# A change to a kernel

A Trainium2 kernel in Tile. Each change is traced through the code before it is run; then its result is given, and at the end why.

## The inputs

From the reference program:

~~~python
kernel_name = 'mk_xattn_ffn_d4_seqx_r8_09b288'
~~~

The reference program's inputs, by name, type and shape:

~~~text
x: float32 [4, 256, 256]
ctx_1024: float32 [4, 512, 128]
mask_BxS2_bf1: bool [4, 512]
L0_xattn_Wq: float32 [256, 256]
L0_xattn_bq: float32 [256]
L0_xattn_Wk: float32 [128, 256]
L0_xattn_bk: float32 [256]
L0_xattn_Wv: float32 [128, 256]
L0_xattn_bv: float32 [256]
L0_xattn_Wkv_dca: float32 [128, 512]
L0_xattn_bkv_dca: float32 [512]
L0_xattn_qn_w: float32 [16]
L0_xattn_qn_b: float32 [16]
L0_xattn_kn_w: float32 [16]
L0_xattn_kn_b: float32 [16]
L0_xattn_kn_dca_w: float32 [16]
L0_xattn_kn_dca_b: float32 [16]
L0_xattn_Wo: float32 [256, 256]
L0_xattn_bo: float32 [256]
L0_ffn_w_gate: float32 [256, 1024]
L0_ffn_w_up: float32 [256, 1024]
L0_ffn_w_down: float32 [1024, 256]
L1_xattn_Wq: float32 [256, 2048]
L1_xattn_Wk: float32 [128, 2048]
L1_xattn_Wv: float32 [128, 2048]
L1_xattn_Wo: float32 [2048, 256]
L1_xattn_gq: float32 [128]
L1_xattn_gk: float32 [128]
L1_ffn_in_gamma: float32 [256]
L1_ffn_in_beta: float32 [256]
L1_ffn_agg_w: float32 [256, 256]
L1_ffn_agg_b: float32 [256]
L1_ffn_pn_gamma: float32 [256]
L1_ffn_pn_beta: float32 [256]
L1_ffn_d1_w: float32 [256, 1024]
L1_ffn_d1_b: float32 [1024]
L1_ffn_d2_w: float32 [1024, 256]
L1_ffn_d2_b: float32 [256]
L1_ffn_bc_w: float32 [256, 256]
L1_ffn_bc_b: float32 [256]
L1_ffn_gate_w: float32 [256, 256]
L1_ffn_gate_b: float32 [256]
L1_ffn_out_gamma: float32 [256]
L1_ffn_out_beta: float32 [256]
L2_xattn_Wq: float32 [256, 2048]
L2_xattn_Wk: float32 [128, 1024]
L2_xattn_Wv: float32 [128, 1024]
L2_xattn_Wo: float32 [2048, 256]
L2_ffn_gate_w: float32 [64, 256]
L2_ffn_experts_w1: float32 [64, 176, 256]
L2_ffn_experts_w2: float32 [64, 256, 176]
L2_ffn_shared_gate_up: float32 [704, 256]
L2_ffn_shared_down: float32 [256, 352]
L3_xattn_Wq: float32 [256, 2048]
L3_xattn_Wk: float32 [128, 1024]
L3_xattn_Wv: float32 [128, 1024]
L3_xattn_Wo: float32 [2048, 256]
L3_ffn_gate_w: float32 [256, 32]
L3_ffn_w_gate: float32 [32, 256, 96]
L3_ffn_w_up: float32 [32, 256, 96]
L3_ffn_w_down: float32 [32, 96, 256]
~~~

## The kernel

This version passes the check below. Parts that the changes do not touch are left out, as marked.

~~~python
import math
from contextlib import ExitStack
import concourse.bass as bass
import concourse.tile as tile
from concourse import mybir
from concourse.masks import make_identity, make_upper_triangular
from concourse._compat import with_exitstack
F32 = mybir.dt.float32
U8 = mybir.dt.uint8
AF = mybir.ActivationFunctionType
ALU = mybir.AluOpType
AX = mybir.AxisListType
PSUM = bass.MemoryType.PSUM
DRAM = bass.MemoryType.DRAM
P = 128
B, S, D = 4, 256, 256
T = B * S
NT = T // P
NK = D // P
S2, DC = 512, 128
NKT = S2 // P
H = 16
CH = 512
NCH = T // CH
NEG = -1.0e30
LAYERS = ("a0", "f0", "a1", "f1", "a2", "f2", "a3", "f3")
def row(v, n):
    return v.unsqueeze(0).to_broadcast([n, v.shape[0]])
class Model:
    def __init__(self, ctx: ExitStack, tc: tile.TileContext, aps, out):
        self.tc, self.nc, self.aps, self.out = tc, tc.nc, aps, out
        nc = self.nc
        pool = lambda name, bufs, **kw: ctx.enter_context(tc.tile_pool(name=name, bufs=bufs, **kw))
        self.const = pool("const", 1)
        self.weights = pool("weights", 3)
        self.stats = pool("stats", 4)
        self.acts = pool("acts", 4)
        self.psum = pool("psum", 4, space=PSUM)
        self.dram = pool("dram", 1, space=DRAM)
        self.n_copies = 0
        self.ident = self.const.tile([P, P], F32, name="ident")
        make_identity(nc, self.ident)
        self.half = self.const.tile([P, H], F32, name="half")
        nc.gpsimd.memset(self.half, -0.5)
        self.x = []
        for i in range(NT):
            x = self.const.tile([P, D], F32, name=f"x{i}")
            nc.sync.dma_start(x, aps["x"][i * P : (i + 1) * P, :])
            self.x.append(x)
        self.ctxT = self.const.tile([P, B, S2], F32, name="ctxT")
        nc.sync.dma_start(self.ctxT, aps["ctxT"].rearrange("d (b s) -> d b s", b=B))
        self.ctx = self.const.tile([P, B, NKT, DC], F32, name="ctx")
        for b in range(B):
            self.transposed(self.ctx[:, b], [self.ctxT[:, b, kt * P : (kt + 1) * P] for kt in range(NKT)], f"ctx_{b}")
    def work(self, name):
        return self.psum.tile([P, 512], F32, tag="work", name=name)
    def held(self, name):
        return self.psum.tile([P, 512], F32, tag="held", name=name)
    def w8(self, shape, name):
        return self.weights.tile(shape, F32, tag="w8", name=name)
    def load(self, t, src):
        self.nc.sync.dma_start(t, src)
        return t
    def copy(self, out, in_):
        self.n_copies += 1
        if self.n_copies % 2:
            self.nc.scalar.copy(out, in_)
        else:
            self.nc.vector.tensor_copy(out, in_)
    def matmuls(self, out, pairs):
        last = len(pairs) - 1
        for n, (lhsT, rhs) in enumerate(pairs):
            self.nc.tensor.matmul(out, lhsT, rhs, start=n == 0, stop=n == last)
    def rsqrt(self, out, var, scale, eps, name):
        n = var.shape[-1]
        p = var.shape[0]
        t = self.stats.tile([P, H], F32, tag="rs", name=f"rs_{name}")
        self.nc.vector.tensor_scalar(t[:p, :n], var, scale, eps, ALU.mult, ALU.add)
        self.nc.gpsimd.tensor_tensor(out, t[:p, :n], self.half[:p, :n], ALU.pow)
    def normalize(self, out, x, eps, name):
        nc, p = self.nc, x.shape[0]
        st = self.stats.tile([P, 6], F32, tag="bn", name=f"bn_{name}")
        mv = self.stats.tile([P, 2], F32, tag="mv", name=f"mv_{name}")
        r = self.stats.tile([P, 1], F32, tag="rstd", name=f"rstd_{name}")
        nc.vector.bn_stats(st[:p], x)
        nc.vector.bn_aggr(mv[:p], st[:p])
        self.rsqrt(r[:p], mv[:p, 1:2], 1.0, eps, name)
        nc.vector.tensor_scalar(out, x, mv[:p, 0:1], r[:p], ALU.subtract, ALU.mult)
    def transposed(self, out, blocks, name):
        ps = self.held(f"tp_{name}")
        w = blocks[0].shape[0]
        for n, block in enumerate(blocks):
            self.nc.tensor.transpose(ps[:, n * w : (n + 1) * w], block, self.ident[:w, :w])
        self.copy(out, ps[:, : len(blocks) * w].rearrange("p (n w) -> p n w", w=w))
    def normed(self, tag, keep=None):
        xnT = []
        for c in range(NCH):
            xT = self.acts.tile([P, NK, CH], F32, tag="xnT", name=f"xnT_{tag}_{c}", bufs=2)
            for i in range(CH // P):
                n = c * (CH // P) + i
                if keep is None:
                    xn = self.acts.tile([P, D], F32, tag="xn", name=f"xn_{tag}_{n}", bufs=3)
                else:
                    xn = keep.tile([P, D], F32, tag="xn_kept", name=f"xn_{tag}_{n}", bufs=NT)
                    self.kept.append(xn)
                self.normalize(xn, self.x[n], 1e-5, f"{tag}_{n}")
                self.transposed(
                    xT[:, :, i * P : (i + 1) * P],
                    [xn[:, k * P : (k + 1) * P] for k in range(NK)],
                    f"{tag}_{n}",
                )
            xnT.append(xT)
        return xnT
    def tokens(self, xnT, k, at, n):
        c, at = divmod(at, CH)
        return xnT[c][:, k, at : at + n]
    def add_to_x(self, i, ps):
        self.nc.vector.tensor_tensor(self.x[i], self.x[i], ps, ALU.add)
    def a0(self):
        nc, aps, tc = self.nc, self.aps, self.tc
        HD, DCA = 16, 16
        MAIN = S2 - DCA
        G = 4
        NG = H // G
        SCALE = HD**-0.5
        EPS = 1e-6
        with tc.tile_pool(name="a0c", bufs=1) as cp, tc.tile_pool(name="a0", bufs=2) as p:
            wq = self.load(cp.tile([P, NK, D], F32, name="a0wq"), aps["L0_xattn_Wq"].rearrange("(k p) n -> p k n", p=P))
            wkv = cp.tile([P, 2, D], F32, name="a0wkv")
            nc.sync.dma_start(wkv[:, 0, :], aps["L0_xattn_Wk"])
            nc.sync.dma_start(wkv[:, 1, :], aps["L0_xattn_Wv"])
            wdca = cp.tile([P, H, 2, HD], F32, name="a0wdca")
# ... lines 133 to 135 left out
            wo = cp.tile([P, NG, D], F32, name="a0wo")
            nc.gpsimd.memset(wo, 0.0)
            wo_src = aps["L0_xattn_Wo"].rearrange("(g j d) n -> j d g n", g=NG, j=G)
            for j in range(G):
                nc.sync.dma_start(wo[32 * j : 32 * j + HD], wo_src[j])
            bq = self.load(cp.tile([P, D], F32, name="bq"), row(aps["L0_xattn_bq"], P))
            bo = self.load(cp.tile([P, D], F32, name="bo"), row(aps["L0_xattn_bo"], P))
            bkv = cp.tile([P, 2, D], F32, name="bkv")
# ... lines 144 to 146 left out
            bkv3 = cp.tile([P, H, 2, HD], F32, name="bkv3")
# ... lines 148 to 156 left out
            affine = cp.tile([P, 6], F32, name="affine")
# ... lines 158 to 161 left out
            q_affine = cp.tile([P, 2], F32, name="q_affine")
            nc.vector.tensor_scalar_mul(q_affine, affine[:, 0:2], SCALE)
            ctx3 = cp.tile([P, 2, B, P], F32, name="ctx3")
# ... lines 165 to 167 left out
            def head_norm(out, t, name):
                mean = p.tile([P, H], F32, tag="hmean", name=f"hm_{name}")
                nc.vector.tensor_reduce(mean, t, AX.X, ALU.add)
                nc.vector.tensor_scalar_mul(mean, mean, 1.0 / HD)
                cen = p.tile([P, H, HD], F32, tag="hcen", name=f"hc_{name}")
                nc.vector.tensor_tensor(cen, t, mean.unsqueeze(2).to_broadcast([P, H, HD]), ALU.subtract)
                sq = p.tile([P, H, HD], F32, tag="hsq", name=f"hs_{name}")
                nc.scalar.activation(sq, cen, AF.Square)
                var = p.tile([P, H], F32, tag="hvar", name=f"hv_{name}")
                nc.vector.tensor_reduce(var, sq, AX.X, ALU.add)
                r = p.tile([P, H], F32, tag="hr", name=f"hr_{name}")
                self.rsqrt(r, var, 1.0 / HD, EPS, name)
                nc.vector.tensor_tensor(out, cen, r.unsqueeze(2).to_broadcast([P, H, HD]), ALU.mult)
            def to_heads(pad, name):
                ps = self.held(f"th_{name}")
                flat = pad.rearrange("p h d -> p (h d)")
                for g in range(NG):
                    nc.tensor.transpose(ps[:, g * P : (g + 1) * P], flat[:, g * P : (g + 1) * P], self.ident)
                return ps.rearrange("p (g t) -> p g t", t=P)
            pads = []
            for n in range(3):
                pad = cp.tile([P, H, 2 * HD], F32, name=f"pad{n}")
# ... lines 190 to 193 left out
            for n in range(2):
                v = cp.tile([P, NKT, H, 2 * HD], F32, name=f"vpad{n}")
# ... lines 196 to 198 left out
            def prepare(b):
                nonlocal n_pads
                qT = p.tile([P, NG, S], F32, tag="qT", name=f"qT_{b}")
                for i in range(S // P):
# ... lines 203 to 205 left out
                    t = p.tile([P, D], F32, tag="q", name=f"q_{name}")
# ... lines 207 to 214 left out
                kT = p.tile([P, NG, S2], F32, tag="kT", name=f"kT_{b}")
                v = vs[b % 2]
                for kt in range(NKT):
# ... lines 218 to 226 left out
                    kv = p.tile([P, H, 2, HD], F32, tag="kv", name=f"kv_{name}")
# ... lines 228 to 245 left out
            def scores(b, h, i, qT, kT):
                g, r = h // G, slice(32 * (h % G), 32 * (h % G) + HD)
                name = f"a0_{b}_{h}_{i}"
                ps = self.work(f"sc_{name}")
                self.matmuls(ps, [(qT[r, g, i * P : (i + 1) * P], kT[r, g, :])])
                return self.softmax(p, ps, name, [(0, MAIN), (MAIN, S2)])
            prepared = prepare(0)
            for b in range(B):
                qT, kT, v = prepared
                cT = p.tile([P, NG, S], F32, tag="cT", name=f"cT_{b}", bufs=1)
                units = [(h, i) for h in range(H) for i in range(S // P)]
                weights, pending = {}, []
                def finish(h, i, pr):
                    if i == 0:
                        weights[h] = p.tile([P, NKT, S], F32, tag="PT", name=f"PT_{b}_{h}")
                    self.transposed(
                        weights[h][:, :, i * P : (i + 1) * P],
                        [pr[:, kt * P : (kt + 1) * P] for kt in range(NKT)], f"a0p_{b}_{h}_{i}",
                    )
                    if i == S // P - 1:
                        g, j = divmod(h, G)
                        if j == 0:
                            weights["out"] = self.held(f"pv_a0_{b}_{g}")
                        po = weights["out"]
                        self.matmuls(
                            po[32 * j : 32 * j + 32, :S], [(v[:, kt, h, :], weights[h][:, kt, :]) for kt in range(NKT)]
                        )
                        if j == G - 1:
                            self.copy(cT[:, g, :], po[:, :S])
# ... lines 275 to 288 left out
    def softmax(self, p, ps, name, parts, mask=None, valid=None):
        nc = self.nc
        pr = p.tile([P, S2], F32, tag="probs", name=f"pr_{name}", bufs=4)
        st = self.stats.tile([P, 3, len(parts)], F32, tag=f"sm{len(parts)}", name=f"sm_{name}")
# ... lines 293 to 308 left out
    def attend(self, p, tag, b, heads, share, qT, kT, v, outT, mask=None, valid=None):
        NI = S // P
        pending, weights = [], {}
        def finish(n, h, i, pr):
            m = n % share
            if m == 0 and i == 0:
                weights[0] = p.tile([P, NKT, share * S], F32, tag="PT", name=f"PT_{tag}_{b}_{h}")
            wT, at = weights[0], m * S + i * P
            self.transposed(
                wT[:, :, at : at + P], [pr[:, kt * P : (kt + 1) * P] for kt in range(NKT)], f"{tag}p_{b}_{h}_{i}"
            )
            if m == share - 1 and i == NI - 1:
                po = self.held(f"pv_{tag}_{b}_{h}")
                self.matmuls(po[:, : share * S], [(v(h, kt), wT[:, kt, :]) for kt in range(NKT)])
                self.copy(
                    outT[:, h + 1 - share : h + 1, :], po[:, : share * S].rearrange("p (h t) -> p h t", h=share)
                )
# ... lines 326 to 332 left out
        for unit in pending:
            finish(*unit)
    def project_out(self, tag, b, outT, wo):
        for i in range(S // P):
            ps = self.work(f"o_{tag}_{b}_{i}")
            self.matmuls(ps[:, :D], [(outT[:, h, i * P : (i + 1) * P], wo[:, h, :]) for h in range(H)])
            self.add_to_x(b * (S // P) + i, ps[:, :D])
    def f0(self):
        nc, aps, tc = self.nc, self.aps, self.tc
        I = 1024
        NI = I // P
        Q = I // 4
# ... lines 345 to 347 left out
        with tc.tile_pool(name="f0", bufs=2) as p:
            xnT = self.normed("f0")
            def hidden(i):
                h = p.tile([P, I], F32, tag="h", name=f"h_{i}")
                for n in range(I // 512):
# ... lines 353 to 356 left out
                    g = p.tile([P, 512], F32, tag="g", name=f"gs_{i}_{n}")
                    nc.scalar.activation(g, pg, AF.Silu)
                    nc.vector.tensor_tensor(h[:, cols], pu, g, ALU.mult)
                mag = p.tile([P, I], F32, tag="mag", name=f"mag_{i}")
# ... lines 361 to 363 left out
                for m in range(3):
                    c = p.tile([P, 3 - m, Q], F32, tag=f"c{m}", name=f"c{m}_{i}")
# ... lines 366 to 368 left out
                total = p.tile([P, 4, Q], F32, tag="total", name=f"tot_{i}")
# ... lines 370 to 384 left out
            def down(i, h):
                hT = p.tile([P, NI, P], F32, tag="hT", name=f"hT_{i}")
                for n in range(0, NI, 4):
                    self.transposed(
                        hT[:, n : n + 4, :], [h[:, m * P : (m + 1) * P] for m in range(n, n + 4)], f"f0_{i}_{n}"
                    )
                ps = self.held(f"d_{i}")
                self.matmuls(ps[:, :D], [(hT[:, n, :], wd[:, n, :]) for n in range(NI)])
                self.add_to_x(i, ps[:, :D])
            before = None
            for i in range(NT):
                h = hidden(i)
                if before is not None:
                    down(i - 1, before)
                before = h
            down(NT - 1, before)
    def a1(self):
        nc, aps, tc = self.nc, self.aps, self.tc
        HD = 128
        HG = 4
        EPS = 1e-5
        wk, wv = self.w8([P, H * HD], "a1wk"), self.w8([P, H * HD], "a1wv")
        self.load(wk, aps["L1_xattn_Wk"])
        self.load(wv, aps["L1_xattn_Wv"])
        with tc.tile_pool(name="a1c", bufs=1) as cp, tc.tile_pool(name="a1", bufs=2) as p:
            wq = cp.tile([P, NK, H * HD], F32, name="a1wq")
            self.load(wq, aps["L1_xattn_Wq"].rearrange("(k p) n -> p k n", p=P))
            wo = self.load(cp.tile([P, H, D], F32, name="a1wo"), aps["L1_xattn_Wo"].rearrange("(h p) n -> p h n", p=P))
            g = cp.tile([P, 2], F32, name="gqk")
            nc.sync.dma_start(g[:, 0:1], aps["L1_xattn_gq"].unsqueeze(1))
            nc.sync.dma_start(g[:, 1:2], aps["L1_xattn_gk"].unsqueeze(1))
            nc.vector.tensor_scalar_mul(g[:, 0:1], g[:, 0:1], 1.0 / math.sqrt(HD))
            xnT = self.normed("a1")
            def head_rms(ps, outT, gain, name):
                sq = p.tile([P, HG * HD], F32, tag="sq", name=f"sq_{name}")
                nc.scalar.activation(sq, ps, AF.Square)
                ss = self.stats.tile([P, HG], F32, tag="ss", name=f"ss_{name}")
                nc.vector.tensor_reduce(ss, sq.rearrange("p (h d) -> p h d", h=HG), AX.X, ALU.add)
                r = self.stats.tile([P, HG], F32, tag="rr", name=f"rr_{name}")
                self.rsqrt(r, ss, 1.0 / HD, EPS, name)
                n = p.tile([P, HG, HD], F32, tag="nrm", name=f"nrm_{name}")
                nc.vector.tensor_tensor(
                    n, ps.rearrange("p (h d) -> p h d", h=HG), r.unsqueeze(2).to_broadcast([P, HG, HD]), ALU.mult
                )
                pt = self.held(f"t_{name}")
                for h in range(HG):
                    nc.tensor.transpose(pt[:, h * P : (h + 1) * P], n[:, h, :], self.ident)
                nc.scalar.mul(outT, pt.rearrange("p (h t) -> p h t", h=HG), gain)
            def prepare(b, hg):
                cols = slice(hg * HG * HD, (hg + 1) * HG * HD)
                qT = p.tile([P, HG, S], F32, tag="qT", name=f"qT1_{b}_{hg}")
                kT = p.tile([P, HG, S2], F32, tag="kT", name=f"kT1_{b}_{hg}")
                v = p.tile([P, NKT, HG * HD], F32, tag="v", name=f"v1_{b}_{hg}")
                for i in range(S // P):
                    name = f"a1q_{b}_{hg}_{i}"
                    ps = self.work(f"ps_{name}")
                    self.matmuls(ps, [(self.tokens(xnT, k, b * S + i * P, P), wq[:, k, cols]) for k in range(NK)])
                    head_rms(ps, qT[:, :, i * P : (i + 1) * P], g[:, 0:1], name)
                for kt in range(NKT):
                    name = f"a1k_{b}_{hg}_{kt}"
                    at = slice(kt * P, (kt + 1) * P)
                    ps = self.work(f"ps_{name}")
                    self.matmuls(ps, [(self.ctxT[:, b, at], wk[:, cols])])
                    head_rms(ps, kT[:, :, at], g[:, 1:2], name)
                    pv = self.work(f"pv_{name}")
                    self.matmuls(pv, [(self.ctxT[:, b, at], wv[:, cols])])
                    self.copy(v[:, kt, :], pv)
                return qT, kT, v
            groups = [(b, hg) for b in range(B) for hg in range(H // HG)]
            prepared = prepare(*groups[0])
            for n, (b, hg) in enumerate(groups):
# ... lines 456 to 458 left out
                if hg == 0:
                    outT = p.tile([P, H, S], F32, tag="outT", name=f"outT1_{b}", bufs=1)
                h0 = hg * HG
                self.attend(
                    p, "a1", b, range(h0, h0 + HG), 1,
                    lambda h: qT[:, h - h0, :], lambda h: kT[:, h - h0, :],
                    lambda h, kt: v[:, kt, (h - h0) * HD : (h - h0 + 1) * HD], outT,
                )
                if hg == H // HG - 1:
                    self.project_out("a1", b, outT, wo)
    def weight_products(self, tag, layer, wqk, wvo):
        nc, aps, tc = self.nc, self.aps, self.tc
        HD, KV = 128, 8
        SHARE = H // KV
        with tc.tile_pool(name=f"{tag}st", bufs=2) as st:
            for name, half in (("k", 0), ("v", 1)):
                w = self.load(st.tile([P, KV * HD], F32, tag="w", name=f"{tag}w{name}"), aps[f"{layer}_xattn_W{name}"])
                wT = st.tile([P, KV, DC], F32, tag="wT", name=f"{tag}w{name}T")
                for n in range(0, KV, 4):
                    self.transposed(wT[:, n : n + 4, :], [w[:, m * HD : (m + 1) * HD] for m in range(n, n + 4)],
                                    f"{tag}w{name}_{n}")
                if half == 0:
                    wq_src = aps[f"{layer}_xattn_Wq"].rearrange("(k p) n -> p k n", p=P)
                    for hk in range(0, KV, 2):
                        wq = self.load(st.tile([P, NK, 2 * SHARE * HD], F32, tag="wq", name=f"{tag}wq_{hk}"),
                                       wq_src[:, :, hk * SHARE * HD : (hk + 2) * SHARE * HD])
                        wqT = st.tile([P, NK, 2 * SHARE, P], F32, tag="wqT", name=f"{tag}wqT_{hk}")
                        for k in range(NK):
                            self.transposed(wqT[:, k], [wq[:, k, m * HD : (m + 1) * HD] for m in range(2 * SHARE)],
                                            f"{tag}wq_{hk}_{k}")
                            ps = self.work(f"{tag}wqk_{hk}_{k}")
                            for m in range(2 * SHARE):
                                self.matmuls(ps[:, m * DC : (m + 1) * DC], [(wqT[:, k, m, :], wT[:, hk + m // SHARE, :])])
                            nc.scalar.mul(
                                wqk[:, k, hk * SHARE : (hk + 2) * SHARE, :],
                                ps.rearrange("p (h d) -> p h d", d=DC), 1.0 / math.sqrt(HD),
                            )
                else:
                    wo_src = aps[f"{layer}_xattn_Wo"].rearrange("(h p) n -> p h n", p=P)
                    for hk in range(0, KV, 2):
                        wo = self.load(st.tile([P, 2 * SHARE, D], F32, tag="wo", name=f"{tag}wo_{hk}"),
                                       wo_src[:, hk * SHARE : (hk + 2) * SHARE, :])
                        for m in range(2):
                            h0 = (hk + m) * SHARE
                            ps = self.work(f"{tag}wvo_{hk}_{m}")
                            self.matmuls(ps, [(wT[:, hk + m, :], wo[:, m * SHARE : (m + 1) * SHARE, :])])
                            self.copy(wvo[:, h0 : h0 + SHARE, :], ps.rearrange("p (h n) -> p h n", n=D))
    def gqa(self, tag, layer):
        nc, aps, tc = self.nc, self.aps, self.tc
        NI = S // P
        with tc.tile_pool(name=f"{tag}w", bufs=1) as wp, ExitStack() as later:
            wqk = wp.tile([P, NK, H, DC], F32, name=f"{tag}wqk")
            wvo = wp.tile([P, H, D], F32, name=f"{tag}wvo")
            self.weight_products(tag, layer, wqk, wvo)
            p = later.enter_context(tc.tile_pool(name=tag, bufs=2))
            xnT = self.normed(tag)
            def masks(b):
                m8 = p.tile([P, S2], U8, tag="m8", name=f"m8_{tag}_{b}")
                nc.sync.dma_start(m8, aps["mask"][b : b + 1, :].to_broadcast([P, S2]))
                mask = p.tile([P, S2], F32, tag="mask", name=f"mask_{tag}_{b}")
                nc.vector.tensor_copy(mask, m8)
                valid = p.tile([P, 1], F32, tag="valid", name=f"valid_{tag}_{b}")
                nc.vector.tensor_reduce(valid, mask, AX.X, ALU.max)
                nc.vector.tensor_scalar(mask, mask, 1.0, -NEG, ALU.subtract, ALU.mult)
                return mask, valid
            def queries(b, h):
                ps = self.work(f"q_{tag}_{b}_{h}")
                for m in range(2):
                    self.matmuls(
                        ps[:, m * S : (m + 1) * S],
                        [(wqk[:, k, h + m, :], self.tokens(xnT, k, b * S, S)) for k in range(NK)],
                    )
                qT = p.tile([P, 2, S], F32, tag="qT", name=f"qT_{tag}_{b}_{h}", bufs=3)
                nc.scalar.copy(qT, ps.rearrange("p (m t) -> p m t", m=2))
                return qT
            def probabilities(b, h, i, qT, mask):
                name = f"{tag}_{b}_{h}_{i}"
                ps = self.work(f"sc_{name}")
                self.matmuls(ps, [(qT[:, h % 2, i * P : (i + 1) * P], self.ctxT[:, b, :])])
                pr = p.tile([P, S2], F32, tag="probs", name=f"pr_{name}", bufs=6)
                st = self.stats.tile([P, 2], F32, tag="sm_g", name=f"sm_{name}", bufs=6)
                nc.vector.tensor_tensor_reduce(pr, ps, mask, -1.0, -3 * NEG, ALU.add, ALU.min, accum_out=st[:, 0:1])
                nc.scalar.activation(pr, pr, AF.Exp, bias=st[:, 0:1], scale=-1.0, accum_out=st[:, 1:2])
                return pr, st
            def finish(b, h, i, pr, st, valid):
                nc.vector.reciprocal(st[:, 0:1], st[:, 1:2])
                nc.vector.tensor_scalar(pr, pr, st[:, 0:1], valid, ALU.mult, ALU.mult)
                if h % 2 == 0 and i == 0:
                    self.wT = p.tile([P, NKT, 2, S], F32, tag="PT", name=f"PT_{tag}_{b}_{h}")
                self.transposed(
                    self.wT[:, :, h % 2, i * P : (i + 1) * P],
                    [pr[:, kt * P : (kt + 1) * P] for kt in range(NKT)], f"{tag}p_{b}_{h}_{i}",
                )
                if h % 2 == 1 and i == NI - 1:
                    po = self.held(f"pv_{tag}_{b}_{h}")
                    self.matmuls(
                        po, [(self.ctx[:, b, kt, :], self.wT[:, kt].rearrange("p h t -> p (h t)")) for kt in range(NKT)]
                    )
                    self.copy(outT[b][:, h - 1 : h + 1, :], po.rearrange("p (h t) -> p h t", h=2))
                    if h == H - 1:
                        self.project_out(tag, b, outT[b], wvo)
            groups = [(b, h) for b in range(B) for h in range(0, H, 2)]
            outT, pending = {}, []
            qT, (mask, valid) = queries(*groups[0]), masks(0)
            for n, (b, h0) in enumerate(groups):
                if h0 == 0:
                    outT[b] = p.tile([P, H, S], F32, tag="outT", name=f"outT_{tag}_{b}")
                if n + 1 < len(groups):
                    nb, nh = groups[n + 1]
                    following = queries(nb, nh), (masks(nb) if nh == 0 else (mask, valid))
                for h in (h0, h0 + 1):
                    for i in range(NI):
                        pending.append((b, h, i, *probabilities(b, h, i, qT, mask), valid))
# ... lines 572 to 576 left out
    def a2(self):
        self.gqa("a2", "L2")
    def a3(self):
        self.gqa("a3", "L3")
    def f1(self):
        nc, aps, tc = self.nc, self.aps, self.tc
        HID, STEPS = 1024, 4
        NH = HID // P
        EPS = 1e-6
        w = self.w8([P, 3, NK, D], "f1w")
        for n, name in enumerate(("agg", "bc", "gate")):
            nc.sync.dma_start(w[:, n], aps[f"L1_ffn_{name}_w"].rearrange("(k p) n -> p k n", p=P))
        d1 = self.load(self.w8([P, NK, HID], "f1d1"), aps["L1_ffn_d1_w"].rearrange("(k p) n -> p k n", p=P))
        d2 = self.load(self.w8([P, NH, D], "f1d2"), aps["L1_ffn_d2_w"].rearrange("(k p) n -> p k n", p=P))
        with tc.tile_pool(name="f1c", bufs=1) as cp, tc.tile_pool(name="f1", bufs=2) as p:
            rows = {}
            for name in ("in_gamma", "in_beta", "agg_b", "pn_gamma", "pn_beta", "d2_b"):
                rows[name] = self.load(cp.tile([B, D], F32, name=name), row(aps[f"L1_ffn_{name}"], B))
            for name in ("bc_b", "gate_b", "out_gamma", "out_beta"):
                rows[name] = self.load(cp.tile([P, D], F32, name=name), row(aps[f"L1_ffn_{name}"], P))
            d1b = self.load(cp.tile([P, NH], F32, name="d1b"), aps["L1_ffn_d1_b"].rearrange("(n p) -> p n", p=P))
            self.kept = []
            xnT = self.normed("f1", keep=cp)
            xn = self.kept
            last = cp.tile([B, D], F32, name="last")
            for b in range(B):
                nc.sync.dma_start(last[b : b + 1, :], xn[(b + 1) * (S // P) - 1][P - 1 : P, :])
            def layer_norm(out, x, gamma, beta, name):
                self.normalize(out, x, EPS, name)
                nc.vector.tensor_tensor(out, out, gamma, ALU.mult)
                nc.vector.tensor_tensor(out, out, beta, ALU.add)
            def columns(x, name):
                xT = p.tile([P, NK, B], F32, tag="xT", name=f"xT_{name}")
                self.transposed(xT, [x[:, k * P : (k + 1) * P] for k in range(NK)], name)
                return xT
            t = p.tile([B, D], F32, tag="t", name="t_in")
            layer_norm(t, last, rows["in_gamma"], rows["in_beta"], "f1in")
            tT = columns(t, "f1in")
            thought = cp.tile([B, D], F32, name="thought")
            ps = self.held("agg")
            self.matmuls(ps[:B, :D], [(tT[:, k, :], w[:, 0, k, :]) for k in range(NK)])
            nc.vector.tensor_tensor(thought, ps[:B, :D], rows["agg_b"], ALU.add)
            for step in range(STEPS):
                t = p.tile([B, D], F32, tag="t", name=f"t_{step}")
                layer_norm(t, thought, rows["pn_gamma"], rows["pn_beta"], f"f1_{step}")
                tT = columns(t, f"f1_{step}")
                ps = self.held(f"d1_{step}")
                for n in range(NH):
                    self.matmuls(
# ... lines 626 to 628 left out
                hid = p.tile([P, NH, B], F32, tag="hid", name=f"hid_{step}")
# ... lines 630 to 633 left out
                act = p.tile([P, NH, B], F32, tag="act", name=f"act_{step}")
                nc.scalar.activation(act, hid, AF.Gelu)
                ps = self.held(f"d2_{step}")
# ... lines 637 to 639 left out
            thT = columns(thought, "f1th")
            for b in range(B):
                same = p.tile([P, NK, P], F32, tag="same", name=f"same_{b}")
                nc.vector.tensor_copy(same, thT[:, :, b : b + 1].to_broadcast([P, NK, P]))
                ps = self.held(f"bc_{b}")
                self.matmuls(ps[:, :D], [(same[:, k, :], w[:, 1, k, :]) for k in range(NK)])
                spread = p.tile([P, D], F32, tag="spread", name=f"spread_{b}")
                nc.vector.tensor_tensor(spread, ps[:, :D], rows["bc_b"], ALU.add)
                for i in range(b * (S // P), (b + 1) * (S // P)):
                    ps = self.work(f"gate_{i}")
                    self.matmuls(ps[:, :D], [(self.tokens(xnT, k, i * P, P), w[:, 2, k, :]) for k in range(NK)])
                    gate = p.tile([P, D], F32, tag="gate", name=f"gate_{i}")
                    nc.vector.tensor_tensor(gate, ps[:, :D], rows["gate_b"], ALU.add)
                    nc.scalar.activation(gate, gate, AF.Sigmoid)
                    o = p.tile([P, D], F32, tag="o", name=f"o_{i}")
# ... lines 655 to 658 left out
    def route(self, p, tag, xnT, w, E, K, capacity=None):
        nc = self.nc
        combT = p.tile([E, T], F32, name=f"{tag}combT", bufs=1)
        PAD = 8 - K
        if capacity is not None:
            ones = p.tile([P, P], F32, name=f"{tag}ones", bufs=1)
            nc.gpsimd.memset(ones, 1.0)
            before = p.tile([P, P], F32, name=f"{tag}before", bufs=1)
            make_upper_triangular(nc, before, 1.0, diag=False)
            taken = p.tile([P, E], F32, name=f"{tag}taken", bufs=1)
            nc.gpsimd.memset(taken, 0.0)
        for i in range(NT):
            name = f"{tag}_{i}"
            ps = self.work(f"r_{name}")
            self.matmuls(ps[:, :E], [(self.tokens(xnT, k, i * P, P), w[:, k, :]) for k in range(NK)])
            st = self.stats.tile([P, 5], F32, tag="route", name=f"st_{name}")
            pr = p.tile([P, E + PAD], F32, tag="pr", name=f"pr_{name}")
            nc.vector.tensor_reduce(st[:, 0:1], ps[:, :E], AX.X, ALU.max, negate=True)
            nc.scalar.activation(pr[:, :E], ps[:, :E], AF.Exp, bias=st[:, 0:1], accum_out=st[:, 1:2])
            nc.vector.reciprocal(st[:, 2:3], st[:, 1:2])
            nc.vector.tensor_scalar_mul(pr[:, :E], pr[:, :E], st[:, 2:3])
            if PAD:
                nc.vector.memset(pr[:, E:], 2.0)
            top = p.tile([P, 8], F32, tag="top", name=f"top_{name}")
            nc.vector.max(top, pr)
            left = p.tile([P, E + PAD], F32, tag="left", name=f"left_{name}")
            nc.vector.match_replace(left, top, pr, -1.0)
            comb = p.tile([P, E], F32, tag="comb", name=f"comb_{name}")
            nc.vector.scalar_tensor_tensor(
                comb, left[:, :E], 0.0, pr[:, :E], ALU.is_lt, ALU.mult, accum_out=st[:, 3:4]
            )
            nc.vector.reciprocal(st[:, 4:5], st[:, 3:4])
            nc.vector.tensor_scalar_mul(comb, comb, st[:, 4:5])
            if capacity is not None:
                chosen = p.tile([P, E], F32, tag="chosen", name=f"chosen_{name}")
                nc.vector.tensor_scalar(chosen, left[:, :E], 0.0, None, ALU.is_lt)
                place = self.work(f"place_{name}")
                self.matmuls(place[:, :E], [(before, chosen), (ones, taken)])
                nc.vector.scalar_tensor_tensor(
                    comb, place[:, :E], float(capacity), comb, ALU.is_lt, ALU.mult
                )
                nc.vector.tensor_tensor(taken, taken, chosen, ALU.add)
            pt = self.work(f"ct_{name}")
            nc.tensor.transpose(pt[:E, :P], comb, self.ident)
            self.copy(combT[:, i * P : (i + 1) * P], pt[:E, :P])
        comb = self.dram.tile([E, T], F32, name=f"{tag}comb")
        nc.sync.dma_start(comb, combT)
        return comb
    def spread_rows(self, p, tag, comb, at, inner):
        cb = p.tile([P, T], F32, tag="cb", name=f"cb_{tag}_{at}", bufs=3)
        n = 0
        while n < P:
            e, r = divmod(at + n, inner)
            m = min(inner - r, P - n)
            self.nc.sync.dma_start(cb[n : n + m, :], comb[e : e + 1, :].to_broadcast([m, T]))
            n += m
        return cb
    def accumulate(self, tag, jobs):
        nc = self.nc
        acc = [[self.held(f"acc_{tag}_{c}_{f}") for f in range(NK)] for c in range(NCH)]
        pending, n = [], [0] * NCH
        def down(c, wd, h):
            for f in range(NK):
                nc.tensor.matmul(
                    acc[c][f], wd[:, f * P : (f + 1) * P], h, start=n[c] == 0, stop=n[c] == len(jobs) - 1
                )
            n[c] += 1
# ... lines 726 to 731 left out
        for unit in pending:
            down(*unit)
        return acc
    def add_features(self, p, tag, acc):
        for c in range(NCH):
            y = []
            for f in range(NK):
                t = p.tile([P, CH], F32, tag="y", name=f"y_{tag}_{c}_{f}")
                self.copy(t, acc[c][f])
                y.append(t)
            for i in range(CH // P):
                pt = self.work(f"yt_{tag}_{c}_{i}")
                for f in range(NK):
                    self.nc.tensor.transpose(pt[:, f * P : (f + 1) * P], y[f][:, i * P : (i + 1) * P], self.ident)
                self.add_to_x(c * (CH // P) + i, pt[:, :D])
    def f2(self):
        nc, aps, tc = self.nc, self.aps, self.tc
        E, I, K = 64, 176, 6
        SH = 2 * I
        GR = 8
        NJ = E * I // P
        sgu = self.w8([P, NK, 2 * SH], "f2sgu")
        self.load(sgu, aps["L2_sguT"].rearrange("(k p) n -> p k n", p=P))
        ns = -(-SH // P)
        sd = self.w8([P, ns, D], "f2sd")
# ... lines 757 to 759 left out
        w1 = aps["L2_w1T"].rearrange("(k p) n -> p k n", p=P)
        w2 = aps["L2_w2T"].rearrange("(j p) n -> p j n", p=P)
        with tc.tile_pool(name="f2", bufs=2) as p:
            gw = p.tile([P, NK, E], F32, name="f2gw", bufs=1)
            self.load(gw, aps["L2_gwT"].rearrange("(k p) n -> p k n", p=P))
            xnT = self.normed("f2")
            comb = self.route(p, "f2", xnT, gw, E, K)
            def shared(n):
                m = min(P, SH - n * P)
                def hidden(c):
                    pg, pu = self.work(f"sg_{n}_{c}"), self.work(f"su_{n}_{c}")
                    for ps, at in ((pg, n * P), (pu, SH + n * P)):
                        self.matmuls(ps[:m], [(sgu[:, k, at : at + m], xnT[c][:, k, :]) for k in range(NK)])
                    g = p.tile([P, CH], F32, tag="g", name=f"sgs_{n}_{c}", bufs=3)
                    nc.scalar.activation(g[:m], pg[:m], AF.Silu)
                    h = p.tile([P, CH], F32, tag="h", name=f"sh_{n}_{c}", bufs=3)
                    nc.vector.tensor_tensor(h[:m], pu[:m], g[:m], ALU.mult)
                    return h[:m]
                return lambda: (hidden, sd[:m, n, :])
            loaded = {}
            def routed(j):
                def job():
                    if j % GR == 0:
                        loaded["w1"] = self.load(p.tile([P, NK, GR * P], F32, tag="w1", name=f"f2w1_{j}"), w1[:, :, j * P : (j + GR) * P])
                        loaded["w2"] = self.load(p.tile([P, GR, D], F32, tag="w2", name=f"f2w2_{j}"), w2[:, j : j + GR, :])
                    w1j, w2j = loaded["w1"], loaded["w2"]
                    at = (j % GR) * P
                    cb = self.spread_rows(p, "f2", comb, j * P, I)
                    def hidden(c):
                        ps = self.work(f"e_{j}_{c}")
                        self.matmuls(ps, [(w1j[:, k, at : at + P], xnT[c][:, k, :]) for k in range(NK)])
                        g = p.tile([P, CH], F32, tag="g", name=f"g_{j}_{c}", bufs=3)
                        nc.scalar.activation(g, ps, AF.Silu)
                        h = p.tile([P, CH], F32, tag="h", name=f"h_{j}_{c}", bufs=3)
                        nc.vector.tensor_tensor(h, g, cb[:, c * CH : (c + 1) * CH], ALU.mult)
                        return h
                    return hidden, w2j[:, j % GR, :]
                return job
            acc = self.accumulate("f2", [shared(n) for n in range(ns)] + [routed(j) for j in range(NJ)])
            self.add_features(p, "f2", acc)
    def f3(self):
        nc, aps, tc = self.nc, self.aps, self.tc
        E, I, K = 32, 96, 8
        CAP = 2 * (T * K // E)
        GR = 8
        NJ = E * I // P
# ... lines 806 to 808 left out
        with tc.tile_pool(name="f3", bufs=2) as p:
            gw = p.tile([P, NK, E], F32, name="f3gw", bufs=1)
            self.load(gw, aps["L3_ffn_gate_w"].rearrange("(k p) n -> p k n", p=P))
            xnT = self.normed("f3")
            comb = self.route(p, "f3", xnT, gw, E, K, CAP)
            loaded = {}
            def routed(j):
                def job():
                    if j % GR == 0:
                        cols = slice(j * P, (j + GR) * P)
                        loaded["g"] = self.load(p.tile([P, NK, GR * P], F32, tag="wg", name=f"f3wg_{j}"), wg[:, :, cols])
                        loaded["u"] = self.load(p.tile([P, NK, GR * P], F32, tag="wu", name=f"f3wu_{j}"), wu[:, :, cols])
                        loaded["d"] = self.load(p.tile([P, GR, D], F32, tag="wd", name=f"f3wd_{j}"), wd[:, j : j + GR, :])
                    wgj, wuj, wdj = loaded["g"], loaded["u"], loaded["d"]
                    at = (j % GR) * P
                    cb = self.spread_rows(p, "f3", comb, j * P, I)
                    def hidden(c):
                        pg, pu = self.work(f"g3_{j}_{c}"), self.work(f"u3_{j}_{c}")
                        for ps, w in ((pg, wgj), (pu, wuj)):
                            self.matmuls(ps, [(w[:, k, at : at + P], xnT[c][:, k, :]) for k in range(NK)])
                        g = p.tile([P, CH], F32, tag="g", name=f"gs3_{j}_{c}", bufs=3)
                        nc.scalar.activation(g, pg, AF.Silu)
                        nc.gpsimd.tensor_tensor(g, g, cb[:, c * CH : (c + 1) * CH], ALU.mult)
                        h = p.tile([P, CH], F32, tag="h", name=f"h3_{j}_{c}", bufs=3)
                        nc.vector.tensor_tensor(h, pu, g, ALU.mult)
                        return h
                    return hidden, wdj[:, j % GR, :]
                return job
            acc = self.accumulate("f3", [routed(j) for j in range(NJ)])
            self.add_features(p, "f3", acc)
    def store(self):
        for i in range(NT):
            self.nc.sync.dma_start(self.out[i * P : (i + 1) * P, :], self.x[i])
@with_exitstack
def kernel_body(ctx: ExitStack, tc: tile.TileContext, aps, out, layers=LAYERS):
    model = Model(ctx, tc, aps, out)
    for layer in layers:
        getattr(model, layer)()
    model.store()
_AS_GIVEN = (
# ... lines 849 to 874 left out
def kernel(**inputs):
# ... lines 876 to 880 left out
    arrays, aps = {}, {}
    for name, a in _laid_out(inputs).items():
        arrays[f"in_{name}_dram"] = a
        aps[name] = nc.dram_tensor(
            f"in_{name}_dram", a.shape, _mybir.dt.from_np(a.dtype), kind="ExternalInput"
        ).ap()
    out = nc.dram_tensor("out_0_dram", (T, D), F32, kind="ExternalOutput").ap()
# ... lines 888 to 892 left out
~~~

## The check

Each version is built for the chip and then run in the instruction-level simulator with its race detector on. The run must end, and the outputs must be finite and agree with the reference within bounds. A version can fail by a data race, a semaphore race, a deadlock, NaN or inf, wrong values, a read of memory that it has not written, or a refusal by the build. The simulator fills memory that was never written with NaN and refuses most reads of bytes that still belong to an earlier tile. Tile gives a tile its slot at its first write; tiles of one tag take their slots in the order in which the code first writes them, while other ready work may be reordered; a deadlock over slots is found when the kernel is built.

## Change 1, to the kernel above

~~~diff
--- before.py
+++ after.py
@@ -24,8 +24,14 @@
 NCH = T // CH
 NEG = -1.0e30
 LAYERS = ("a0", "f0", "a1", "f1", "a2", "f2", "a3", "f3")
+LAYER_OF = {"a2": "L2", "a3": "L3"}
 def row(v, n):
     return v.unsqueeze(0).to_broadcast([n, v.shape[0]])
+def drain(steps, n=None):
+    while n is None or n > 0:
+        if next(steps, "end") == "end":
+            return
+        n = None if n is None else n - 1
 class Model:
     def __init__(self, ctx: ExitStack, tc: tile.TileContext, aps, out):
         self.tc, self.nc, self.aps, self.out = tc, tc.nc, aps, out
@@ -33,11 +39,13 @@
         pool = lambda name, bufs, **kw: ctx.enter_context(tc.tile_pool(name=name, bufs=bufs, **kw))
         self.const = pool("const", 1)
         self.weights = pool("weights", 3)
+        self.products = pool("products", 1)
         self.stats = pool("stats", 4)
         self.acts = pool("acts", 4)
         self.psum = pool("psum", 4, space=PSUM)
         self.dram = pool("dram", 1, space=DRAM)
         self.n_copies = 0
+        self.ready = None
         self.ident = self.const.tile([P, P], F32, name="ident")
         make_identity(nc, self.ident)
         self.half = self.const.tile([P, H], F32, name="half")
@@ -86,8 +94,8 @@
         nc.vector.bn_aggr(mv[:p], st[:p])
         self.rsqrt(r[:p], mv[:p, 1:2], 1.0, eps, name)
         nc.vector.tensor_scalar(out, x, mv[:p, 0:1], r[:p], ALU.subtract, ALU.mult)
-    def transposed(self, out, blocks, name):
-        ps = self.held(f"tp_{name}")
+    def transposed(self, out, blocks, name, bank=None):
+        ps = (bank or self.held)(f"tp_{name}")
         w = blocks[0].shape[0]
         for n, block in enumerate(blocks):
             self.nc.tensor.transpose(ps[:, n * w : (n + 1) * w], block, self.ident[:w, :w])
@@ -466,51 +474,56 @@
                 )
                 if hg == H // HG - 1:
                     self.project_out("a1", b, outT, wo)
-    def weight_products(self, tag, layer, wqk, wvo):
-        nc, aps, tc = self.nc, self.aps, self.tc
+    def weight_products(self, st, tag):
+        nc, aps = self.nc, self.aps
+        layer = LAYER_OF[tag]
         HD, KV = 128, 8
         SHARE = H // KV
-        with tc.tile_pool(name=f"{tag}st", bufs=2) as st:
-            for name, half in (("k", 0), ("v", 1)):
-                w = self.load(st.tile([P, KV * HD], F32, tag="w", name=f"{tag}w{name}"), aps[f"{layer}_xattn_W{name}"])
-                wT = st.tile([P, KV, DC], F32, tag="wT", name=f"{tag}w{name}T")
-                for n in range(0, KV, 4):
-                    self.transposed(wT[:, n : n + 4, :], [w[:, m * HD : (m + 1) * HD] for m in range(n, n + 4)],
-                                    f"{tag}w{name}_{n}")
-                if half == 0:
-                    wq_src = aps[f"{layer}_xattn_Wq"].rearrange("(k p) n -> p k n", p=P)
-                    for hk in range(0, KV, 2):
-                        wq = self.load(st.tile([P, NK, 2 * SHARE * HD], F32, tag="wq", name=f"{tag}wq_{hk}"),
-                                       wq_src[:, :, hk * SHARE * HD : (hk + 2) * SHARE * HD])
-                        wqT = st.tile([P, NK, 2 * SHARE, P], F32, tag="wqT", name=f"{tag}wqT_{hk}")
-                        for k in range(NK):
-                            self.transposed(wqT[:, k], [wq[:, k, m * HD : (m + 1) * HD] for m in range(2 * SHARE)],
-                                            f"{tag}wq_{hk}_{k}")
-                            ps = self.work(f"{tag}wqk_{hk}_{k}")
-                            for m in range(2 * SHARE):
-                                self.matmuls(ps[:, m * DC : (m + 1) * DC], [(wqT[:, k, m, :], wT[:, hk + m // SHARE, :])])
-                            nc.scalar.mul(
-                                wqk[:, k, hk * SHARE : (hk + 2) * SHARE, :],
-                                ps.rearrange("p (h d) -> p h d", d=DC), 1.0 / math.sqrt(HD),
-                            )
+        wqk = self.products.tile([P, NK, H, DC], F32, tag="wqk", name=f"{tag}wqk")
+        wvo = self.products.tile([P, H, D], F32, tag="wvo", name=f"{tag}wvo")
+        self.wqk, self.wvo = wqk, wvo
+        wq_src = aps[f"{layer}_xattn_Wq"].rearrange("(k p) n -> p k n", p=P)
+        wo_src = aps[f"{layer}_xattn_Wo"].rearrange("(h p) n -> p h n", p=P)
+        for name in "kv":
+            w = self.load(st.tile([P, KV * HD], F32, tag="w", name=f"{tag}w{name}"), aps[f"{layer}_xattn_W{name}"])
+            wT = st.tile([P, KV, DC], F32, tag="wT", name=f"{tag}w{name}T")
+            for n in range(0, KV, 4):
+                self.transposed(wT[:, n : n + 4, :], [w[:, m * HD : (m + 1) * HD] for m in range(n, n + 4)],
+                                f"{tag}w{name}_{n}", self.work)
+                yield
+            for hk in range(0, KV, 2):
+                h0 = hk * SHARE
+                if name == "k":
+                    wq = self.load(st.tile([P, NK, 2 * SHARE * HD], F32, tag="wq", name=f"{tag}wq_{hk}"),
+                                   wq_src[:, :, h0 * HD : (h0 + 2 * SHARE) * HD])
+                    wqT = st.tile([P, NK, 2 * SHARE, P], F32, tag="wqT", name=f"{tag}wqT_{hk}")
+                    for k in range(NK):
+                        self.transposed(wqT[:, k], [wq[:, k, m * HD : (m + 1) * HD] for m in range(2 * SHARE)],
+                                        f"{tag}wq_{hk}_{k}", self.work)
+                        yield
+                    for k in range(NK):
+                        ps = self.work(f"{tag}wqk_{hk}_{k}")
+                        for m in range(2 * SHARE):
+                            self.matmuls(ps[:, m * DC : (m + 1) * DC], [(wqT[:, k, m, :], wT[:, hk + m // SHARE, :])])
+                        nc.scalar.mul(wqk[:, k, h0 : h0 + 2 * SHARE, :], ps.rearrange("p (h d) -> p h d", d=DC),
+                                      1.0 / math.sqrt(HD))
+                        yield
                 else:
-                    wo_src = aps[f"{layer}_xattn_Wo"].rearrange("(h p) n -> p h n", p=P)
-                    for hk in range(0, KV, 2):
-                        wo = self.load(st.tile([P, 2 * SHARE, D], F32, tag="wo", name=f"{tag}wo_{hk}"),
-                                       wo_src[:, hk * SHARE : (hk + 2) * SHARE, :])
-                        for m in range(2):
-                            h0 = (hk + m) * SHARE
-                            ps = self.work(f"{tag}wvo_{hk}_{m}")
-                            self.matmuls(ps, [(wT[:, hk + m, :], wo[:, m * SHARE : (m + 1) * SHARE, :])])
-                            self.copy(wvo[:, h0 : h0 + SHARE, :], ps.rearrange("p (h n) -> p h n", n=D))
-    def gqa(self, tag, layer):
+                    wo = self.load(st.tile([P, 2 * SHARE, D], F32, tag="wq", name=f"{tag}wo_{hk}"),
+                                   wo_src[:, h0 : h0 + 2 * SHARE, :])
+                    for m in range(2):
+                        ps = self.work(f"{tag}wvo_{hk}_{m}")
+                        self.matmuls(ps, [(wT[:, hk + m, :], wo[:, m * SHARE : (m + 1) * SHARE, :])])
+                        self.copy(wvo[:, h0 + m * SHARE : h0 + (m + 1) * SHARE, :], ps.rearrange("p (h n) -> p h n", n=D))
+                        yield
+    def gqa(self, tag):
         nc, aps, tc = self.nc, self.aps, self.tc
         NI = S // P
-        with tc.tile_pool(name=f"{tag}w", bufs=1) as wp, ExitStack() as later:
-            wqk = wp.tile([P, NK, H, DC], F32, name=f"{tag}wqk")
-            wvo = wp.tile([P, H, D], F32, name=f"{tag}wvo")
-            self.weight_products(tag, layer, wqk, wvo)
-            p = later.enter_context(tc.tile_pool(name=tag, bufs=2))
+        if self.ready != tag:
+            with tc.tile_pool(name=f"{tag}st", bufs=2) as st:
+                drain(self.weight_products(st, tag))
+        with tc.tile_pool(name=tag, bufs=2) as p:
+            wqk, wvo = self.wqk, self.wvo
             xnT = self.normed(tag)
             def masks(b):
                 m8 = p.tile([P, S2], U8, tag="m8", name=f"m8_{tag}_{b}")
@@ -575,9 +588,9 @@
             for unit in pending:
                 finish(*unit)
     def a2(self):
-        self.gqa("a2", "L2")
+        self.gqa("a2")
     def a3(self):
-        self.gqa("a3", "L3")
+        self.gqa("a3")
     def f1(self):
         nc, aps, tc = self.nc, self.aps, self.tc
         HID, STEPS = 1024, 4
@@ -588,7 +601,9 @@
             nc.sync.dma_start(w[:, n], aps[f"L1_ffn_{name}_w"].rearrange("(k p) n -> p k n", p=P))
         d1 = self.load(self.w8([P, NK, HID], "f1d1"), aps["L1_ffn_d1_w"].rearrange("(k p) n -> p k n", p=P))
         d2 = self.load(self.w8([P, NH, D], "f1d2"), aps["L1_ffn_d2_w"].rearrange("(k p) n -> p k n", p=P))
-        with tc.tile_pool(name="f1c", bufs=1) as cp, tc.tile_pool(name="f1", bufs=2) as p:
+        with tc.tile_pool(name="f1c", bufs=1) as cp, tc.tile_pool(name="f1", bufs=2) as p, tc.tile_pool(name="f1st", bufs=2) as st:
+            products = self.weight_products(st, "a2")
+            self.ready = "a2"
             rows = {}
             for name in ("in_gamma", "in_beta", "agg_b", "pn_gamma", "pn_beta", "d2_b"):
                 rows[name] = self.load(cp.tile([B, D], F32, name=name), row(aps[f"L1_ffn_{name}"], B))
@@ -611,6 +626,7 @@
                 return xT
             t = p.tile([B, D], F32, tag="t", name="t_in")
             layer_norm(t, last, rows["in_gamma"], rows["in_beta"], "f1in")
+            drain(products, 4)
             tT = columns(t, "f1in")
             thought = cp.tile([B, D], F32, name="thought")
             ps = self.held("agg")
@@ -619,6 +635,7 @@
             for step in range(STEPS):
                 t = p.tile([B, D], F32, tag="t", name=f"t_{step}")
                 layer_norm(t, thought, rows["pn_gamma"], rows["pn_beta"], f"f1_{step}")
+                drain(products, 4)
                 tT = columns(t, f"f1_{step}")
                 ps = self.held(f"d1_{step}")
                 for n in range(NH):
@@ -633,10 +650,12 @@
                 )
                 act = p.tile([P, NH, B], F32, tag="act", name=f"act_{step}")
                 nc.scalar.activation(act, hid, AF.Gelu)
+                drain(products, 2)
                 ps = self.held(f"d2_{step}")
                 self.matmuls(ps[:B, :D], [(act[:, n, :], d2[:, n, :]) for n in range(NH)])
                 nc.vector.tensor_tensor(thought, thought, ps[:B, :D], ALU.add)
                 nc.vector.tensor_tensor(thought, thought, rows["d2_b"], ALU.add)
+            drain(products)
             thT = columns(thought, "f1th")
             for b in range(B):
                 same = p.tile([P, NK, P], F32, tag="same", name=f"same_{b}")
@@ -759,7 +778,9 @@
             nc.sync.dma_start(sd[:m, n, :], aps["L2_sdT"][n * P : n * P + m, :])
         w1 = aps["L2_w1T"].rearrange("(k p) n -> p k n", p=P)
         w2 = aps["L2_w2T"].rearrange("(j p) n -> p j n", p=P)
-        with tc.tile_pool(name="f2", bufs=2) as p:
+        with tc.tile_pool(name="f2", bufs=2) as p, tc.tile_pool(name="f2st", bufs=2) as st:
+            products = self.weight_products(st, "a3")
+            self.ready = "a3"
             gw = p.tile([P, NK, E], F32, name="f2gw", bufs=1)
             self.load(gw, aps["L2_gwT"].rearrange("(k p) n -> p k n", p=P))
             xnT = self.normed("f2")
@@ -779,6 +800,8 @@
             loaded = {}
             def routed(j):
                 def job():
+                    if j % 3 == 2:
+                        drain(products, 1)
                     if j % GR == 0:
                         loaded["w1"] = self.load(p.tile([P, NK, GR * P], F32, tag="w1", name=f"f2w1_{j}"), w1[:, :, j * P : (j + GR) * P])
                         loaded["w2"] = self.load(p.tile([P, GR, D], F32, tag="w2", name=f"f2w2_{j}"), w2[:, j : j + GR, :])
~~~

### Trace

1. The diff, hunk by hunk.
- Globals: `LAYER_OF` and `drain(steps, n)`.
- `__init__`: SBUF pool `products` (bufs 1, open for the whole kernel) and `self.ready = None`.
- `transposed`: optional `bank`, so the PSUM tag may be `work` instead of `held`.
- `weight_products`: becomes a generator. `wqk` and `wvo` move to `products`, staging goes to a caller's pool `st`, Wo slices share tag `wq`, and all its PSUM tiles are `work`.
- `gqa`: runs the generator only if `self.ready != tag`, then reads `self.wqk, self.wvo`.
- `a2`, `a3`: the layer argument is dropped.
- `f1`: pool `f1st`, generator for a2, drains of 4, then (4 and 2) over four steps, then the rest.
- `f2`: pool `f2st`, generator for a3, one drain for each `j % 3 == 2`.

2. `drain`. A bare `yield` gives None, and `None == "end"` is false, so each `next` runs one unit and n drops by one. n = 4 makes four calls. n = None loops until "end". An exhausted generator keeps returning "end", so a surplus call returns harmlessly.

3. Units in the generator. For "k": n = 0, 4 gives 2 yields; hk = 0, 2, 4, 6 gives 2 transposes and 2 products each, 16 yields. For "v": 2 yields, then 4 × 2 = 8. The total is 18 + 10 = 28, and no work follows the last yield.

4. Is f1's generator finished before a2? The counted drains give 4 + 4 × 6 = 28, and `drain(products)` takes whatever is left. All of `wqk` and `wvo` is written before `thT`.

5. Is f2's generator finished before a3, given no final drain? NJ = 64 × 176 / 128 = 88. The j with `j % 3 == 2` run 2, 5, ..., 86, which is (86 − 2)/3 + 1 = 29 calls against 28 units. The 28th comes at j = 83, and the 29th at j = 86 only ends the generator. The loop of `accumulate` that calls the jobs is left out, but its printed `stop=n[c] == len(jobs) - 1` needs every job's `down` to run for both chunks, so each job is called.

6. Which product does each reader see? `self.wqk, self.wvo = wqk, wvo` runs at the first `next`: inside f1 for a2, and at j = 2 of f2 for a3. a2 binds its locals in `gqa` after f1 and before f2, and its closures `queries` and `finish` use those locals. a3 has `self.ready == "a3"` and binds the second pair. Neither reads the other layer's tile.

7. Coverage and indices. For wqk, at hk = 0, 2, 4, 6, h0 = 0, 4, 8, 12, and `wqk[:, k, h0 : h0 + 2 * SHARE, :]` covers four heads each, heads 0 to 15 for both k. Wq columns `h0 * HD : (h0 + 4) * HD` are 512 wide, matching the tile's `2 * SHARE * HD` = 512. For wvo, hk = 2, m = 1 writes `wvo[:, 6:8, :]`; the removed code had h0 = (2 + 1) × 2 = 6. At hk = 6, m = 1 the slice is 14:16. Every row is written before its use.

8. Staging slots. Tag `wq` holds [P, 2, 512] and then [P, 4, 256], both 4096 bytes. The first Wo load takes the slot of `wq_4`, whose transposes were emitted units earlier. `wT` has two slots: k's and v's, and k's is not needed once v begins. `wqT` has two slots; the tile for hk = 4 waits for hk = 0's four matmuls per k, which are earlier on the tensor queue. No wait points forward in the code.

9. PSUM in f2. The pool has 4 `work` and 4 `held` tiles of 512 fp32, all eight banks. The `acc` tiles are NCH × NK = 4 `held` tiles that live through every job. Would a transpose inside a job wait for a `held` slot that is never freed? Each `transposed` in the generator passes `self.work`, so it takes a `work` bank, which `self.copy` then empties. The bound method is truthy, so `bank or self.held` selects it.

10. Circular waits over `work`. Each unit takes one `work` tile and evacuates it before its yield. `hidden` of `routed` takes one, that of `shared` two, and each reader follows at once; pending jobs carry SBUF `h`, not PSUM. The scalar evacuation into a3's `wqk` waits for a2's tile to be released (bufs 1), and all of a2's readers are in earlier code that needs nothing from f2. The chain runs backwards only.

11. Accumulation flags. The acc groups stay open while the generator's matmuls issue `start=True`. The Trainium skill's PSUM page says `first_mm` clears bits only in the bank it writes, over the quadrants written. The generator's banks are `work` and the acc banks are `held`, so no partial sum loses its bits. Within a `work` bank the four 128-column products are single-matmul groups with nothing to accumulate.

12. Operands. Transposes and matmuls write fp32 PSUM from SBUF, scalar and vector evacuate, and the loads are plain fp32 DMAs on sync. GpSimd gains nothing, so no new operand meets PSUM from there. The changed parity of `n_copies` only swaps scalar with vector copies, and both may read PSUM.

13. Space in f2, bytes per partition. Fixed pools: const 25152 (512 + 64 + three of 8192), weights 3 × 8192 = 24576, products 16384 + 16384 = 32768, acts 8192 + 3072 = 11264, stats about 1472 with 32-byte padding. Sum 95232. f2's pool is near 67776 and `f2st` is 4 tags × 2 × 4096 = 32768, giving 195776, clear of about 208 KiB.

14. Space in a1, where `products` now stays resident though unused. a1c: 16384 + 16384 + 32 = 32800. a1: qT 8192, kT 16384, v 16384, sq 4096, nrm 4096, outT 16384, PT 8192, probs 8192, together 81920. Total 95232 + 32800 + 81920 = 209952 against about 212,800, leaving about 2,900 bytes. The SBUF page of the Trainium skill gives the usable size only as about 208 KiB, so the margin is thin but positive, as far as the printed tiles show. f1 is near 160 KiB and a0 near 190 KiB. The gqa layers now hold no staging beside their own pool.

15. Neighbours in f1. The counted drains fall between `layer_norm` and `columns`, and between the Gelu and the `d2` matmul. They write only `st`, `products` and `work` tiles, disjoint from `t`, `act`, `thought` and the `held` tiles. Tile orders each pair by its tile accesses. Locals `st` and `products` do not rebind anything in the printed lines.

16. Weighing. No fault was found. The riskiest access is a3's read of `wvo[:, 14:16]` without a final drain, closed by 29 drains against 28 units; next is a1's space, with about 2,900 bytes to spare. The forecast is that the version passes, with a refusal for space as the leading alternative.

Verdict before the run: it passes the check (chance of passing: 86 in 100).

### Result

The version passed the check. It also gave the right result on a Trainium2 chip.

## Why change 1 passed

A near version deadlocked:

~~~text
DeadlockException: Deadlock detected!
Tile a3wq_4_13076 (needed by I-13077, InstDMACopy from kernel.py::70) is waiting for a slot of tag 'wq' of pool 'f2st' (bufs=2); all of that tag's slots are held by a3wq_0_12514, a3wq_2_12797.
Tile tp_a3wk_0_12378 (needed by I-12379, InstMatmult from kernel.py::101) is waiting for a slot of tag 'held' of pool 'psum' (bufs=4); all of that tag's slots are held by acc_f2_0_0_12254, acc_f2_0_1_12255, acc_f2_1_0_12256, acc_f2_1_1_12257.
Tile f2w1_24_12894 (needed by I-12895, InstDMACopy from kernel.py::70) is waiting for a slot of tag 'w1' of pool 'f2' (bufs=2); all of that tag's slots are held by f2w1_16_12704, f2w1_8_12523.
[cut]
~~~

From that version to this one:

~~~diff
--- before.py
+++ after.py
@@ -95,6 +95,6 @@
         self.rsqrt(r[:p], mv[:p, 1:2], 1.0, eps, name)
         nc.vector.tensor_scalar(out, x, mv[:p, 0:1], r[:p], ALU.subtract, ALU.mult)
-    def transposed(self, out, blocks, name):
-        ps = self.held(f"tp_{name}")
+    def transposed(self, out, blocks, name, bank=None):
+        ps = (bank or self.held)(f"tp_{name}")
         w = blocks[0].shape[0]
         for n, block in enumerate(blocks):
@@ -490,5 +490,5 @@
             for n in range(0, KV, 4):
                 self.transposed(wT[:, n : n + 4, :], [w[:, m * HD : (m + 1) * HD] for m in range(n, n + 4)],
-                                f"{tag}w{name}_{n}")
+                                f"{tag}w{name}_{n}", self.work)
                 yield
             for hk in range(0, KV, 2):
@@ -500,5 +500,5 @@
                     for k in range(NK):
                         self.transposed(wqT[:, k], [wq[:, k, m * HD : (m + 1) * HD] for m in range(2 * SHARE)],
-                                        f"{tag}wq_{hk}_{k}")
+                                        f"{tag}wq_{hk}_{k}", self.work)
                         yield
                     for k in range(NK):
~~~

The weak place is f2. `accumulate` takes four `acc` tiles from tag `held` (NCH × NK = 4, bufs=4) and keeps them until `add_features`. The a3 products are built inside those jobs by `drain(products, 1)`, and they begin with transposes into PSUM. `ps = (bank or self.held)(f"tp_{name}")` with `self.work` passed at both generator calls puts them in the other four banks, which each transposing unit empties by `self.copy` before its `yield`.

The near version lacks only that argument. Its message names the pair: `tp_a3wk_0_12378` waits for `held`, and all slots are held by `acc_f2_0_0_12254` to `acc_f2_1_1_12257`. Those accumulators end only after all jobs, and the `work` tiles of later jobs come, in the order of first writes, behind those of products that need the stuck transposes, so the wait closes on itself. The waits of `a3wq_4_13076` and `f2w1_24_12894` are likely consequences: the transposes and matmuls that would free their slots sit behind the stuck one.

The rule comes from the code and the message: a tile that lives across all the jobs must not fill a tag that those jobs allocate from, where later jobs wait behind the work that needs the new tile. Counts hold as well: 28 units against 4 + 4 × 6 = 28 counted drains in f1 and 29 in f2.

The trace in hindsight. The forecast was right. Step 9 decided it: four live `acc` tiles fill `held`, and the generator's transposes take `work`; the near version's message confirms it. Not one step is false. The sums recount: 28 units, 29 drain calls with the 28th at j = 83, 195776 bytes in f2, and 209952 in a1 with about 2,900 to spare. Step 5 rests partly on the left-out loop of `accumulate`, argued from the printed `stop` flag; step 14 sums only printed tiles. The pass settles both doubts: a1 fits, and a3's products are complete.

To carry over. When work is interleaved into a loop that holds accumulators in PSUM, count the slots of each tag that the accumulators occupy for the whole loop, and check that every PSUM tile of the inserted work comes from a tag that is released within the loop.
